# A change to a kernel

A Trainium2 kernel in Tile for eight cores. Each change is traced through the code before it is run; then its result is given, and at the end why.

## The inputs

From the reference program:

~~~python
kernel_name = 'mk_xattn_ffn_d1_seqx_r2_be86ed'
~~~

The reference program's inputs, by name, type and shape, before any split over the cores:

~~~text
x: bfloat16 [2, 2048, 512]
ctx_1024: bfloat16 [2, 77, 512]
mask_Bx1x1xS2_ff1: bfloat16 [2, 1, 1, 77]
L0_xattn_wq: bfloat16 [512, 512]
L0_xattn_bq: bfloat16 [512]
L0_xattn_wk: bfloat16 [512, 512]
L0_xattn_bk: bfloat16 [512]
L0_xattn_wv: bfloat16 [512, 512]
L0_xattn_bv: bfloat16 [512]
L0_xattn_wo: bfloat16 [512, 512]
L0_xattn_bo: bfloat16 [512]
L0_ffn_w_q: bfloat16 [512, 2048]
L0_ffn_bn_gamma: bfloat16 [2048]
L0_ffn_bn_beta: bfloat16 [2048]
L0_ffn_keys: bfloat16 [8, 128, 2, 128]
L0_ffn_down_embed: bfloat16 [16384, 512]
L0_ffn_up_embed: bfloat16 [16384, 512]
~~~

## The kernel

This version passes the check below. Parts that the changes do not touch are left out, as marked.

~~~python
import concourse.bass as bass
import concourse.tile as tile
from concourse import mybir
F32 = mybir.dt.float32
F32R = mybir.dt.float32r
BF = mybir.dt.bfloat16
U16 = mybir.dt.uint16
U32 = mybir.dt.uint32
ALU = mybir.AluOpType
ACT = mybir.ActivationFunctionType
AX = mybir.AxisListType
GROUPS = [list(range(8))]
def input_shard_spec():
    return {
        "x": ("core_a", ("core_b", "hbm"), None),
        "ctx_1024": ("core_a", None, None),
        "mask_Bx1x1xS2_ff1": ("core_a", None, None, None),
    }
def kernel(tc, ins, outs):
    nc = tc.nc
    x_d = ins["x"][0]
    ctx_d = ins["ctx_1024"][0]
# ... lines 23 to 25 left out
    NT, H, S2 = 4, 16, 77
    ND = 320
    HSLOT = 22
    from contextlib import ExitStack
    with ExitStack() as st:
        cp = st.enter_context(tc.sbuf_pool(name="const", bufs=1))
        wk = st.enter_context(tc.sbuf_pool(name="work", bufs=2))
        ps = st.enter_context(tc.psum_pool(name="ps", bufs=1))
        big = st.enter_context(tc.sbuf_pool(name="big", bufs=1))
        class At:
            def __init__(self, start, end):
                self.o, self.end = start, end
            def tile(self, shape, dt, name, **kw):
                n = 1
                for v in shape[1:]:
                    n *= v
                n = -(-n * {BF: 2, U16: 2}.get(dt, 4) // 32) * 32
                t = big.tile(shape, dt, name=name, tag=name, offset=self.o)
                self.o += n
                assert self.o <= self.end, (name, self.o, self.end)
                return t
        GEND = 128 * ND * 2
        SOFF = GEND + HSLOT * 4 * ND * 2
        XOFF = SOFF + 3 * 4096
        HEND = XOFF
        ap = At(GEND, SOFF - 16384)
        sa = At(SOFF, HEND)
        def over(shape, dt, name, offset):
            return big.tile(shape, dt, name=name, tag=name, offset=offset)
        QOFF, KOFF = 32768, 65536
        cnt = [0, 0]
        def psA(shape, dt=F32):
            cnt[0] += 1
            if cnt[0] % 5 < 3:
                return ps.tile(shape, dt, name="psA", tag="psA", bufs=3)
            return ps.tile(shape, dt, name="psG", tag="psG", bufs=2)
        def psB(shape, dt=F32):
            return ps.tile(shape, dt, name="psB", tag="psB", bufs=2)
        nc.scalar.preload_act_table_set("natural_log_exp_and_others")
        x_sb = over([128, NT, 512], BF, "x_sb", XOFF)
        xv = x_d.rearrange("(j p) d -> p j d", p=128)
        nc.sync.dma_start(out=x_sb[:, 0:2, :], in_=xv[:, 0:2, :])
        ctx_sb = ap.tile([S2, 512], BF, name="ctx_sb")
        nc.scalar.dma_start(out=ctx_sb[:], in_=ctx_d)
        nc.sync.dma_start(out=x_sb[:, 2:4, :], in_=xv[:, 2:4, :])
        dn_own = over([128, 16, 512], BF, "dn_own", KOFF)
        dT_own = over([128, 16, 4, 128], BF, "dT_own", SOFF - 16384)
        wqf = over([128, 4, 2048], F32R, "wqf", 0)
        W = {}
        rzo = ap.o
        for n in ("wk", "wq", "wv", "wo"):
            W[n] = ap.tile([128, 4, 512], BF, name=n)
        def loadw(n, e):
            e.dma_start(out=W[n][:], in_=ins["L0_xattn_" + n].rearrange("(k p) e -> p k e", p=128))
# ... lines 80 to 86 left out
        rows = ap.tile([40, 128], BF, name="rows")
# ... lines 88 to 91 left out
        brow = ap.tile([1, 2, 512], BF, name="brow")
        mrep = ap.tile([128, S2], BF, name="mrep")
        nc.scalar.dma_start(out=mrep[:], in_=mask_d[0, 0, 0, :].partition_broadcast(128))
        mcol = ap.tile([S2, 1], BF, name="mcol")
# ... lines 96 to 103 left out
        keys_sb = ap.tile([128, 8, 256], BF, name="keys_sb")
        nc.sync.dma_start(out=keys_sb[:], in_=ins["L0_ffn_keys"].rearrange("h k p d -> k h (p d)"))
        ident = cp.tile([128, 128], BF, name="ident")
        nc.gpsimd.memset(ident[:], 1.0)
        nc.gpsimd.affine_select(out=ident[:], in_=ident[:], pattern=[[-1, 128]], compare_op=ALU.is_equal, fill=0.0, base=0, channel_multiplier=1)
        ones = cp.tile([128, 128], BF, name="ones")
        nc.vector.memset(ones[:], 1.0)
        epst = cp.tile([128, 1], F32, name="epst")
        nc.vector.memset(epst[:], 1e-5)
        iota8 = cp.tile([128, 8], F32, name="iota8")
        nc.gpsimd.iota(iota8[:], pattern=[[1, 8]], base=0, channel_multiplier=0, allow_small_or_imprecise_dtypes=True)
        nm = ap.tile([128, NT, 128], BF, name="nm")
        nc.gpsimd.memset(nm[:], 0.0)
        identf = cp.tile([128, 128], F32, name="identf")
        nc.gpsimd.tensor_copy(identf[:], ident[:])
        selc = ap.tile([128, 4], F32, name="selc")
        nc.vector.tensor_reduce(selc[:], ident[:].rearrange("p (q g) -> p g q", g=32)[:, 0:4, :], axis=AX.X, op=ALU.add)
        sel = ap.tile([128, 4, S2], BF, name="sel")
        nc.vector.tensor_copy(sel[:], selc[:].unsqueeze(2).to_broadcast([128, 4, S2]))
        def ln_stats(mv, j, xin):
            st6 = wk.tile([128, 6], F32, name="st6", bufs=4)
            nc.vector.bn_stats(st6[:], xin)
            nc.vector.bn_aggr(mv[:, j, :], st6[:])
        def ln_rstd(rs, mv):
            nc.scalar.activation(rs, mv, ACT.Ln, bias=epst[:])
            nc.scalar.activation(rs, rs, ACT.Exp, scale=-0.5)
        def psX(hf, shape, dt=F32):
            if hf:
                return ps.tile(shape, dt, name="psG", tag="psG", bufs=2)
            return ps.tile(shape, dt, name="psA", tag="psA", bufs=3)
        SC = 32.0 ** -0.5
        colT = cp.tile([128, 40], F32, name="colT")
        mv1 = ap.tile([128, NT, 2], F32, name="mv1")
        rs1 = ap.tile([128, NT], F32, name="rs1")
        xnT = ap.tile([128, 4, 512], BF, name="xnT")
        qT = ap.tile([128, 4, 512], BF, name="qT")
        mb = ap.tile([128, S2], BF, name="mb")
        mcb = ap.tile([S2, 1], BF, name="mcb")
        mcf = ap.tile([S2, 1], F32, name="mcf")
        ctxT = ap.tile([128, 4, S2], BF, name="ctxT")
        kT = ap.tile([128, 4, S2], BF, name="kT")
        v_sb = ap.tile([S2, 512], BF, name="v_sb")
        def ln1(jj):
            for j in (2 * jj, 2 * jj + 1):
                ln_stats(mv1, j, x_sb[:, j, :])
            ln_rstd(rs1[:, 2 * jj:2 * jj + 2], mv1[:, 2 * jj:2 * jj + 2, 1])
            for j in (2 * jj, 2 * jj + 1):
                xn = sa.tile([128, 512], BF, name="xn%d" % j)
                nc.vector.tensor_scalar(xn[:], x_sb[:, j, :], mv1[:, j, 0:1], rs1[:, j:j + 1], ALU.subtract, ALU.mult)
                pt = psB([128, 4, 128], BF)
                for k in range(4):
                    nc.tensor.transpose(pt[:, k, :], xn[:, k * 128:(k + 1) * 128], ident[:])
                (nc.vector.tensor_copy if j % 2 else nc.scalar.copy)(xnT[:, :, j * 128:(j + 1) * 128], pt[:])
        def qhalf(hf):
            cs = slice(256 * hf, 256 * hf + 256)
            for mm in range(2):
                pq = psX(hf, [128, 2, 256])
                for m in range(2):
                    for k in range(4):
                        nc.tensor.matmul(pq[:, m, :], W["wq"][:, k, (2 * mm + m) * 128:(2 * mm + m + 1) * 128], xnT[:, k, cs], start=(k == 0), stop=(k == 3))
                for m in range(2):
                    c = 32 + 2 * mm + m
                    if m:
                        nc.scalar.activation(qT[:, 2 * mm + m, cs], pq[:, m, :], ACT.Identity, scale=SC, bias=colT[:, c:c + 1])
                    else:
                        nc.vector.tensor_scalar(qT[:, 2 * mm + m, cs], pq[:, m, :], SC, colT[:, c:c + 1], ALU.mult, ALU.add)
        ln1(0)
        pg = psB([128, 40], BF)
        nc.tensor.transpose(pg[:], rows[:], ident[:40, :40])
        nc.vector.tensor_copy(colT[:], pg[:])
        nc.vector.tensor_scalar(colT[:, 32:36], colT[:, 32:36], SC, None, ALU.mult)
        nc.vector.tensor_scalar(mb[:], mrep[:], 1.0, 1.0e9, ALU.subtract, ALU.mult)
        pt = psB([128, 4, S2 + 1], BF)
        for k in range(4):
            nc.tensor.transpose(pt[:, k, :S2], ctx_sb[:, k * 128:(k + 1) * 128], ident[:S2, :S2])
        nc.vector.tensor_copy(ctxT[:], pt[:, :, :S2])
        pk = psB([128, 4, S2])
        for m in range(4):
            for k in range(4):
                nc.tensor.matmul(pk[:, m, :], W["wk"][:, k, m * 128:(m + 1) * 128], ctxT[:, k, :], start=(k == 0), stop=(k == 3))
        for m in range(4):
            nc.vector.tensor_scalar(kT[:, m, :], pk[:, m, :], colT[:, 36 + m:37 + m], None, ALU.add)
        qhalf(0)
        ln1(1)
        nc.vector.tensor_scalar(mcb[:], mcol[:], 1.0, 1.0e9, ALU.subtract, ALU.mult)
        nc.vector.tensor_copy(mcf[:], mcb[:])
        nmT = ap.tile([128, 512], BF, name="nmT")
        def rowmax(hf):
            for j in (2 * hf, 2 * hf + 1):
                for q in range(4):
                    pq = psX(hf, [128, 4, S2])
                    r = slice(32 * q, 32 * q + 32)
                    nc.tensor.matmul(pq[:], ones[32 * q:32 * q + 1, :], mb[32 * q:32 * q + 1, :].unsqueeze(1).to_broadcast([1, 4, S2]), start=True, stop=False)
                    for g in range(4):
                        nc.tensor.matmul(pq[:, g, :], qT[r, g, j * 128:(j + 1) * 128], kT[r, g, :], start=False, stop=(g == 3))
                    nc.vector.tensor_reduce(nm[:, j, 32 * q:32 * q + 4], pq[:], axis=AX.X, op=ALU.max, negate=True)
                pt = psB([128, 128], BF)
                nc.tensor.transpose(pt[:], nm[:, j, :], ident[:])
                nc.scalar.copy(nmT[:, j * 128:(j + 1) * 128], pt[:])
        aT = over([S2, 2, 4, 4, 256], BF, "aT", QOFF + 16384)
        cT = sa.tile([128, 4, 512], BF, name="cT")
        def exps(hf):
            cs = slice(256 * hf, 256 * hf + 256)
            for gp_ in range(2):
                for q in range(4):
                    r = slice(32 * q, 32 * q + 32)
                    pq = psX(hf, [S2, 2, 256])
                    for g in range(2):
                        nc.tensor.matmul(pq[:, g, :], kT[r, 2 * gp_ + g, :], qT[r, 2 * gp_ + g, cs], start=True, stop=False)
                        nc.tensor.matmul(pq[:, g, :], sel[r, 2 * gp_ + g, :], nmT[r, cs], start=False, stop=True)
                    nc.scalar.activation(aT[:, hf, q, 2 * gp_:2 * gp_ + 2, :], pq[:], ACT.Exp, bias=mcf[:])
        def context(hf):
            cs = slice(256 * hf, 256 * hf + 256)
            for gp_ in range(2):
                pc, pz = psB([128, 2, 256]), psB([128, 2, 256])
                for q in range(4):
                    nc.tensor.matmul(pz[32 * q:32 * q + 32, :, :], ones[:S2, :32], aT[:, hf, q, 2 * gp_:2 * gp_ + 2, :], start=True, stop=True)
                for q in range(4):
                    for g in range(2):
                        h = 4 * (2 * gp_ + g) + q
                        nc.tensor.matmul(pc[32 * q:32 * q + 32, g, :], v_sb[:, h * 32:h * 32 + 32], aT[:, hf, q, 2 * gp_ + g, :], start=True, stop=True)
                rz = over([128, 2, 256], F32, "rz%d%d" % (hf, gp_), rzo + 2048 * (2 * hf + gp_))
                nc.scalar.activation(rz[:], pz[:], ACT.Ln)
                nc.scalar.activation(rz[:], rz[:], ACT.Exp, scale=-1.0)
                nc.vector.tensor_tensor(cT[:, 2 * gp_:2 * gp_ + 2, cs], pc[:], rz[:], ALU.mult)
        x1 = cp.tile([128, NT, 512], BF, name="x1")
        x2g = cp.tile([128, 2, 512], BF, name="x2g")
        x2T = over([128, 4, 512], F32R, "x2T", KOFF + 8192)
        x2Tb = cp.tile([128, 4, ND], BF, name="x2Tb")
        mv2 = cp.tile([128, NT, 2], F32, name="mv2")
        rs2 = cp.tile([128, NT], F32, name="rs2")
        def x2half(hf):
            pos = {}
            for j in (2 * hf, 2 * hf + 1):
                po = psX(hf, [128, 512])
                pos[j] = po
                nc.tensor.matmul(po[:], ident[:], x_sb[:, j, :], start=True, stop=False)
                nc.tensor.matmul(po[:], ones[0:1, :], brow[:, 1, :], start=False, stop=False)
                for k in range(4):
                    nc.tensor.matmul(po[:], cT[:, k, j * 128:(j + 1) * 128], W["wo"][:, k, :], start=False, stop=(k == 3))
                ln_stats(mv2, j, po[:])
                ln_rstd(rs2[:, j:j + 1], mv2[:, j, 1:2])
                x2f = over([128, 512], F32, "x2f%d" % j, rzo + 2048 * j)
                nc.vector.tensor_scalar(x2f[:], po[:], mv2[:, j, 0:1], rs2[:, j:j + 1], ALU.subtract, ALU.mult)
                pt = psX(hf, [128, 4, 128])
                for k in range(4):
                    nc.tensor.transpose(pt[:, k, :], x2f[:, k * 128:(k + 1) * 128], identf[:])
                (nc.vector.tensor_copy if j % 2 else nc.scalar.copy)(x2T[:, :, j * 128:(j + 1) * 128], pt[:])
                nc.scalar.copy(x1[:, j, :], po[:])
                if j == 0:
                    nc.scalar.copy(x2g[:, 0, :], x2f[:])
                if j == 1:
                    nc.scalar.copy(x2g[64:128, 1, :], x2f[64:128, :])
                    nc.sync.dma_start(out=x2g[0:64, 1, :], in_=x2g[64:128, 1, :])
            if hf:
                nc.vector.tensor_copy(x2Tb[:, :, 64:320], x2T[:, :, 256:512])
            else:
                nc.vector.tensor_copy(x2Tb[:, :, 0:64], x2T[:, :, 128:192])
        rowmax(0)
        pv = psB([S2, 512])
        for k in range(4):
            nc.tensor.matmul(pv[:], ctxT[:, k, :], W["wv"][:, k, :], start=(k == 0), stop=False)
        nc.tensor.matmul(pv[:], ones[0:1, :S2], brow[:, 0, :], start=False, stop=True)
        nc.scalar.copy(v_sb[:], pv[:])
        qhalf(1)
        dT_all = nc.dram_tensor("dT_all", [4, 8, 128, 2048], BF)
        for i in range(0, 16, 2):
            pt = ps.tile([128, 2, 4, 128], BF, name="acc", tag="acc", bufs=1)
            for ii in range(2):
                for k in range(4):
                    nc.tensor.transpose(pt[:, ii, k, :], dn_own[:, i + ii, k * 128:(k + 1) * 128], ident[:])
            (nc.vector.tensor_copy if i % 4 else nc.scalar.copy)(dT_own[:, i:i + 2, :, :], pt[:])
        def send_dT(cc, sem, i, n):
            c, f = i // 4, (i % 4) * 512
            cc.remote_dma_broadcast_einops(dT_all[c][:, :, f:f + 512 * n], dT_own[:, i:i + n, :, :].rearrange("p i k e -> p (i k e)"), remote_sem=sem, repeat="R p f -> S R p f")
            return lambda: cc.wait_inc(sem, 16, acquire=[dT_all[c][:, :, f:f + 512 * n]])
        with tc.collective(replica_groups=GROUPS, shared_outs=[dT_all[0], dT_all[1]], sems=4, stream="dT") as cc:
            for w in [send_dT(cc, cc.sems[i], 2 * i, 2) for i in range(4)]:
                w()
        exps(0)
        rowmax(1)
        context(0)
        exps(1)
        x2half(0)
        context(1)
        x2half(1)
        for k in range(4):
            nc.gpsimd.tensor_copy(wqf[:, k, :], wqb[:, k, :])
        keysT = over([128, 16, 128], F32R, "keysT", KOFF)
        for p in range(2):
            for hh in range(2):
                pt = psB([128, 4, 128], BF)
                for h in range(4):
                    nc.tensor.transpose(pt[:, h, :], keys_sb[:, hh * 4 + h, p * 128:(p + 1) * 128], ident[:])
                nc.vector.tensor_copy(keysT[:, p * 8 + hh * 4:p * 8 + hh * 4 + 4, :], pt[:])
        q2 = big.tile([128, 16, 512], F32R, name="q2", tag="q2", offset=QOFF)
        bnA = cp.tile([128, 16], F32, name="bnA")
        bnB = cp.tile([128, 16], F32, name="bnB")
        halves = [list(range(4)) + list(range(8, 12)), list(range(4, 8)) + list(range(12, 16))]
        allsts = []
        def bn(hh):
            av = allsts[hh][:].rearrange("p r (e o s) -> p e r o s", o=2, s=3)
            tm = wk.tile([128, 8, 8, 2], F32, name="tm", bufs=1)
            s1 = wk.tile([128, 8], F32, name="s1")
            s2 = wk.tile([128, 8], F32, name="s2")
            s3 = wk.tile([128, 8], F32, name="s3")
            mm = wk.tile([128, 8], F32, name="mm")
            yy = wk.tile([128, 8], F32, name="yy")
            iy = wk.tile([128, 8], U32, name="iy")
            nc.vector.tensor_reduce(s1[:], av[:, :, :, :, 1], axis=AX.XY, op=ALU.add)
            nc.vector.tensor_tensor(tm[:], av[:, :, :, :, 1], av[:, :, :, :, 1], ALU.mult)
            nc.vector.tensor_reduce(s3[:], av[:, :, :, :, 2], axis=AX.XY, op=ALU.add)
            nc.vector.tensor_reduce(s2[:], tm[:], axis=AX.XY, op=ALU.add)
            nc.vector.tensor_scalar(s1[:], s1[:], 1.0 / 16, None, ALU.mult)
            nc.vector.scalar_tensor_tensor(s2[:], s2[:], 256.0, s3[:], ALU.mult, ALU.add)
            nc.vector.tensor_tensor(mm[:], s1[:], s1[:], ALU.mult)
            nc.vector.scalar_tensor_tensor(s2[:], s2[:], 1.0 / 4096, mm[:], ALU.mult, ALU.subtract)
            nc.vector.tensor_scalar(s2[:], s2[:], 0.0, 1e-5, ALU.max, ALU.add)
            nc.vector.tensor_scalar(iy[:], s2[:].bitcast(U32), 1, None, ALU.logical_shift_right)
            nc.vector.tensor_scalar(yy[:].bitcast(U32), iy[:], -1.0, float(0x5F3759DF), ALU.mult, ALU.add)
            for _ in range(3):
                nc.vector.tensor_tensor(mm[:], yy[:], yy[:], ALU.mult)
                nc.vector.scalar_tensor_tensor(mm[:], mm[:], -0.5, s2[:], ALU.mult, ALU.mult)
                nc.vector.scalar_tensor_tensor(yy[:], mm[:], 1.5, yy[:], ALU.add, ALU.mult)
            for p in range(2):
                sl = slice(p * 8 + hh * 4, p * 8 + hh * 4 + 4)
                v4 = slice(p * 4, p * 4 + 4)
                nc.vector.tensor_tensor(bnA[:, sl], yy[:, v4], colT[:, sl], ALU.mult)
                nc.vector.tensor_tensor(bnB[:, sl], s1[:, v4], bnA[:, sl], ALU.mult)
                nc.vector.tensor_tensor(bnB[:, sl], colT[:, 16 + p * 8 + hh * 4:16 + p * 8 + hh * 4 + 4], bnB[:, sl], ALU.subtract)
        ks = over([128, 16, 128], F32R, "ks", KOFF + 8192)
        bcol = cp.tile([128, 16], F32R, name="bcol")
        brow2 = over([1, 16, 128], F32R, "brow2", 0)
        onesr = over([1, 128], F32R, "onesr", 8192)
        def norm(hh):
            nc.vector.tensor_copy(bcol[:, hh * 4:hh * 4 + 4], bnB[:, hh * 4:hh * 4 + 4])
            nc.vector.tensor_copy(bcol[:, 8 + hh * 4:8 + hh * 4 + 4], bnB[:, 8 + hh * 4:8 + hh * 4 + 4])
            for i, e in enumerate(halves[hh]):
                if i % 2:
                    nc.scalar.activation(ks[:, e, :], keysT[:, e, :], ACT.Identity, scale=bnA[:, e:e + 1])
                else:
                    nc.vector.tensor_scalar(ks[:, e, :], keysT[:, e, :], bnA[:, e:e + 1], None, ALU.mult)
        def bias_rows():
            nc.scalar.copy(onesr[:], ones[0:1, :])
            for p in range(2):
                for hh in range(2):
                    pq = ps.tile([1, 4, 128], F32, name="psA", tag="psA", bufs=3)
                    e0 = p * 8 + hh * 4
                    for h in range(4):
                        nc.tensor.matmul(pq[:, h, :], bcol[:, e0 + h:e0 + h + 1], keysT[:, e0 + h, :], start=True, stop=True)
                    nc.scalar.copy(brow2[:, e0:e0 + 4, :], pq[:])
        for hh in range(2):
            stats = cp.tile([128, 8, 6], F32, name="stats%d" % hh)
            allst = over([128, 8, 48], F32, "allst%d" % hh, XOFF + 1536 * hh)
            allsts.append(allst)
            for i, e in enumerate(halves[hh]):
                pq = psA([128, 512])
                for k in range(4):
                    nc.tensor.matmul(pq[:], wqf[:, k, e * 128:(e + 1) * 128], x2T[:, k, :], start=(k == 0), stop=(k == 3))
                nc.vector.bn_stats(stats[:, i, :], pq[:])
                nc.scalar.copy(q2[:, e, :], pq[:])
                if hh and i == 3:
                    bn(0)
            with tc.collective(replica_groups=GROUPS, shared_outs=[allst[:]], sems=1) as cc:
                (recv,) = cc.sems
                cc.remote_dma_broadcast_einops(allst[:], stats[:].rearrange("p e s -> p (e s)"), remote_sem=recv, repeat="R p f -> S p R f")
                cc.wait_inc(recv, 16, acquire=[allst[:]])
        norm(0)
        idx_all = cp.tile([128, 2, 64], U32, name="idx_all")
        dups = [cp.tile([128, 3, 128], F32, name="dup%d" % j) for j in range(NT)]
        def sims(j, hh, p):
            pq = ps.tile([128, 4, 128], F32, name="psA", tag="psA", bufs=3)
            e0 = p * 8 + hh * 4
            if j:
                nc.tensor.matmul(pq[:], onesr[:], brow2[:, e0:e0 + 4, :], start=True, stop=False)
            for h in range(4):
                e = e0 + h
                nc.tensor.matmul(pq[:, h, :], q2[:, e, j * 128:(j + 1) * 128], ks[:, e, :], start=not j, stop=False if not j else h == 3)
                if not j:
                    nc.tensor.matmul(pq[:, h, :], bcol[:, e:e + 1].to_broadcast([128, 128]), keysT[:, e, :], start=False, stop=True)
            return pq
        def maxes(pq, m8, i8, p):
            for h in range(4):
                nc.vector.max(m8[:, p, h, :], pq[:, h, :])
                nc.vector.max_index(i8[:, p, h, :], m8[:, p, h, :], pq[:, h, :])
                yield 0.4, 0
        def m8i8():
            return wk.tile([128, 2, 4, 8], F32, name="m8"), wk.tile([128, 2, 4, 8], U16, name="i8")
        def decode(j, hh, m8, i8):
            if8 = wk.tile([128, 2, 4, 8], F32, name="if8")
            nc.vector.tensor_copy(if8[:], i8[:])
            asc = wk.tile([128, 4, 8, 8], F32, name="asc")
            nc.vector.tensor_tensor(asc[:], m8[:, 0].unsqueeze(3).to_broadcast([128, 4, 8, 8]),
                                    m8[:, 1].unsqueeze(2).to_broadcast([128, 4, 8, 8]), ALU.add)
            s8 = wk.tile([128, 4, 8], F32, name="s8")
            p8 = wk.tile([128, 32], U16, name="p8")
            for h in range(4):
                av = asc[:, h].rearrange("p i j -> p (i j)")
                nc.vector.max(s8[:, h, :], av)
                nc.vector.max_index(p8[:, h * 8:h * 8 + 8], s8[:, h, :], av)
                if h % 2:
                    yield 0.5, 0
            pij = wk.tile([128, 2, 32], U16, name="pij")
            nc.vector.tensor_scalar(pij[:, 0, :], p8[:], 3, None, ALU.logical_shift_right)
            nc.vector.tensor_scalar(pij[:, 1, :], p8[:], 7, None, ALU.bitwise_and)
            pf = wk.tile([128, 2, 32], F32, name="pf")
            nc.vector.tensor_copy(pf[:], pij[:])
            eq = wk.tile([128, 64, 8], F32, name="eq")
            nc.vector.tensor_tensor(eq[:], pf[:].rearrange("p i s -> p (i s)").unsqueeze(2).to_broadcast([128, 64, 8]),
                                    iota8[:].unsqueeze(1).to_broadcast([128, 64, 8]), ALU.is_equal)
            yield 0.9, 0
            eqv = eq[:].rearrange("p (h s) k -> p h s k", s=8)
            nc.vector.tensor_tensor(eqv, eqv, if8[:].rearrange("p i h k -> p (i h) k").unsqueeze(2).to_broadcast([128, 8, 8, 8]), ALU.mult)
            dp = dups[j]
            nc.vector.tensor_reduce(dp[:, 0:2, hh * 32:hh * 32 + 32], eq[:].rearrange("p (i s) k -> p i s k", i=2), axis=AX.X, op=ALU.add)
            if j < 2:
                nc.vector.scalar_tensor_tensor(idx_all[:, j, hh * 32:hh * 32 + 32], dp[:, 0, hh * 32:hh * 32 + 32], 128.0, dp[:, 1, hh * 32:hh * 32 + 32], ALU.mult, ALU.add)
            yield 1.3, 0
            th = wk.tile([128, 4, 8], F32, name="th")
            t3 = wk.tile([128, 4, 8], F32, name="t3")
            nc.vector.tensor_tensor(th[:], s8[:], s8[:, :, 0:1].to_broadcast([128, 4, 8]), ALU.subtract)
            nc.scalar.activation(th[:], th[:], ACT.Tanh, scale=0.5)
            nc.vector.tensor_scalar(t3[:], th[:], -1.0, 1.0, ALU.mult, ALU.add)
            yield 0.2, 0
            nc.vector.reciprocal(t3[:], t3[:])
            nc.vector.scalar_tensor_tensor(th[:], th[:], 1.0, t3[:], ALU.add, ALU.mult)
            ssum = wk.tile([128, 4], F32, name="ssum")
            nc.vector.tensor_reduce(ssum[:], th[:], axis=AX.X, op=ALU.add)
            nc.vector.reciprocal(ssum[:], ssum[:])
            nc.vector.tensor_tensor(dp[:, 2, hh * 32:hh * 32 + 32].rearrange("p (h k) -> p h k", k=8), th[:], ssum[:].unsqueeze(2).to_broadcast([128, 4, 8]), ALU.mult)
        m8, i8 = m8i8()
        for p in range(2):
# ... lines 436 to 439 left out
        gp = st.enter_context(tc.sbuf_pool(name="gath", bufs=4))
        oh = st.enter_context(tc.sbuf_pool(name="oneh", bufs=2))
        o_sb = over([128, NT, 512], BF, "o_sb", XOFF)
        identz = cp.tile([128, 128], BF, name="identz")
        nc.gpsimd.memset(identz[:], 0.0)
        nc.gpsimd.tensor_tensor(identz[:, 64:128], ident[:, 0:64], ident[:, 64:128], ALU.add)
        iotaM = cp.tile([128, 128, 8], BF, name="iotaM")
        nc.gpsimd.iota(iotaM[:], pattern=[[1, 128], [0, 8]], base=0, channel_multiplier=0, allow_small_or_imprecise_dtypes=True)
        idxr = cp.tile([128, 32], U32, name="idxr")
        gater = cp.tile([128, 32], F32, name="gater")
        G = over([128, 128, ND], BF, "G", 0)
        GS = 8
        NG = 12
        acc = {}
        def group(g):
            if g < 8:
                return g * GS, idx_all[:, 0, :], dups[0][:, 2, :], x2g[:, 0, :], ident, 0, g == 0, g == 7
            return (g - 8) * GS, idxr[:], gater[:], x2g[:, 1, :], identz, 1, g == 8, g == 11
        gds, gus, hvs, avs, dgs = {}, {}, {}, {}, {}
        def gather(n):
            g, k = n // 16, n % 16
            s0, idx = group(g)[:2]
            if k < 8:
                t = gp.tile([128, 512], BF, name="gd", bufs=5)
                src = wd_d
                gds[n] = t
            else:
                t = gp.tile([128, 512], BF, name="gu", bufs=8)
# ... lines 468 to 471 left out
        def dot(n):
            g, k = n // 16, n % 16
            if k == 0:
                hvs[g] = wk.tile([128, GS], F32, name="hv")
            scr = gp.tile([128, 512], BF, name="scr", bufs=3)
            if k % 2:
                nc.vector.tensor_tensor_reduce(scr[:], gds.pop(n)[:], group(g)[3], 1.0, 0.0, ALU.mult, ALU.add, hvs[g][:, k:k + 1])
                return
            nc.vector.tensor_tensor(scr[:], gds.pop(n)[:], group(g)[3], ALU.mult)
            nc.scalar.activation(scr[:], scr[:], ACT.Identity, accum_out=hvs[g][:, k:k + 1])
        def act_g(g):
            avs[g] = wk.tile([128, GS], F32, name="av_")
            nc.scalar.activation(avs[g][:], hvs[g][:], ACT.Gelu_apprx_tanh)
        def av_g(g):
            s0, _, gates = group(g)[:3]
            nc.vector.tensor_tensor(avs[g][:], avs[g][:], gates[:, s0:s0 + GS], ALU.mult)
        def diag(g, k):
            dg = gp.tile([128, 128], BF, name="dg", bufs=4)
            nc.scalar.activation(dg[:], group(g)[4][:], ACT.Identity, scale=avs[g][:, k:k + 1])
            dgs[g, k] = dg
        def mm_up(g, k):
            _, _, _, _, _, a, first, last = group(g)
            if first and k == 0:
                acc[a] = ps.tile([128, 512], F32, name="acc", tag="acc", bufs=1)
            nc.tensor.matmul(acc[a][:], dgs.pop((g, k))[:], gus.pop(16 * g + 8 + k)[:], start=(first and k == 0), stop=(last and k == 7))
            if last and k == 7:
                r = slice(0, 128) if a == 0 else slice(64, 128)
                nc.vector.tensor_tensor(o_sb[r, a, :], acc[a][r, :], x1[r, a, :], ALU.add)
        def gate(j, nt, t0):
            dp = dups[j]
            nc.vector.tensor_copy(dp[:, :, 64:128], dp[:, :, 0:64])
            pt = ps.tile([128, 3, 128], F32, name="psG", tag="psG", bufs=2)
# ... lines 504 to 506 left out
            S = oh.tile([128, 3, 64], BF, name="S")
# ... lines 508 to 512 left out
            for p0 in range(0, hn + 8, 8):
                if p0 < hn:
                    U = oh.tile([128, 128, 8], BF, name="U")
                    V = oh.tile([128, 128, 8], BF, name="V")
# ... lines 517 to 522 left out
                if prev is not None:
                    for q in range(2):
                        pgs = [ps.tile([128, 4, 128], F32, name="psG", tag="psG", bufs=2) for a in range(2)]
# ... lines 526 to 562 left out
        def stream(name):
            ns[0] += 1
            return over([128, 4, 512], BF, "%s%d" % (name, ns[0]), SOFF + 4096 * (ns[0] % 3))
        def hidden(i):
            c, r = chunks[i]
            dT = stream("dT")
            nc.sync.dma_start(out=dT[:].rearrange("p i e -> p (i e)"), in_=dT_all[c, r])
            h = over([128, 4, ND], BF, "H%d" % i, GEND + (i % HSLOT) * 4 * ND * 2)
            for il in range(4):
                ph = psB([128, ND])
                for k in range(4):
                    nc.tensor.matmul(ph[:], dT[:, il, k * 128:(k + 1) * 128], x2Tb[:, k, :], start=(k == 0), stop=(k == 3))
                nc.scalar.activation(h[:, il, :], ph[:], ACT.Gelu_apprx_tanh)
                yield 0.66
            Hc[i] = h
        accs = []
        def upload(i):
            c, r = chunks[i]
            up = stream("up")
            ix0 = r * 16 + c * 4
            nc.sync.dma_start(out=up[:], in_=wu_d[ix0 * 128:(ix0 + 4) * 128, :].rearrange("(i p) d -> p i d", p=128))
            return up
        def gated(i):
            c, r = chunks[i]
            ix0 = r * 16 + c * 4
            nc.vector.tensor_tensor(Hc[i][:], Hc[i][:], G[:, ix0:ix0 + 4, :], ALU.mult)
        def pe_led():
# ... lines 590 to 593 left out
            accs.extend(ps.tile([128, ND], F32, name="psA", tag="psA", bufs=3) for m in range(3))
            accs.append(ps.tile([128, ND], F32, name="psG", tag="psG", bufs=2))
# ... lines 596 to 606 left out
        ENG = mybir.EngineType
        with tc.manual_schedule(engines={ENG.Pool}):
# ... lines 609 to 631 left out
            def at(n, fn, *a):
                events.setdefault(n, []).append((fn, a))
# ... lines 634 to 670 left out
        def send(j):
            with tc.collective(replica_groups=GROUPS, shared_outs=[every[:, j]], sems=1) as cc:
                (recv,) = cc.sems
                cc.remote_dma_broadcast_einops(every[:, j], o_sb[:, j, :], remote_sem=recv, repeat="R p f -> S p R f")
                cc.wait_inc(recv, 16, acquire=[every[:, j]])
            for a in range(2):
                (nc.scalar if a else nc.sync).dma_start(out=out[a].rearrange("(r j p) d -> j p r d", j=NT, p=128)[j], in_=every[:, j, a * 4:a * 4 + 4, :])
# ... lines 678 to 685 left out
~~~

## The check

Each version is built for the chip and then run in the instruction-level simulator with its race detector on. The run must end, and the outputs must be finite and agree with the reference within bounds. A version can fail by a data race, a semaphore race, a deadlock, NaN or inf, wrong values, a read of memory that it has not written, or a refusal by the build. The simulator fills memory that was never written with NaN and refuses most reads of bytes that still belong to an earlier tile. Tile gives a tile its slot at its first write; tiles of one tag take their slots in the order in which the code first writes them, while other ready work may be reordered; a deadlock over slots is found when the kernel is built.

## Change 1, to the kernel above

~~~diff
--- before.py
+++ after.py
@@ -120,6 +120,9 @@
         nc.vector.tensor_reduce(selc[:], ident[:].rearrange("p (q g) -> p g q", g=32)[:, 0:4, :], axis=AX.X, op=ALU.add)
         sel = ap.tile([128, 4, S2], BF, name="sel")
         nc.vector.tensor_copy(sel[:], selc[:].unsqueeze(2).to_broadcast([128, 4, S2]))
+        ENG = mybir.EngineType
+        ms = ExitStack()
+        ms.enter_context(tc.manual_schedule(engines={ENG.PE, ENG.DVE, ENG.Activation}))
         def ln_stats(mv, j, xin):
             st6 = wk.tile([128, 6], F32, name="st6", bufs=4)
             nc.vector.bn_stats(st6[:], xin)
@@ -143,159 +146,206 @@
         ctxT = ap.tile([128, 4, S2], BF, name="ctxT")
         kT = ap.tile([128, 4, S2], BF, name="kT")
         v_sb = ap.tile([S2, 512], BF, name="v_sb")
-        def ln1(jj):
-            for j in (2 * jj, 2 * jj + 1):
-                ln_stats(mv1, j, x_sb[:, j, :])
-            ln_rstd(rs1[:, 2 * jj:2 * jj + 2], mv1[:, 2 * jj:2 * jj + 2, 1])
-            for j in (2 * jj, 2 * jj + 1):
-                xn = sa.tile([128, 512], BF, name="xn%d" % j)
-                nc.vector.tensor_scalar(xn[:], x_sb[:, j, :], mv1[:, j, 0:1], rs1[:, j:j + 1], ALU.subtract, ALU.mult)
-                pt = psB([128, 4, 128], BF)
-                for k in range(4):
-                    nc.tensor.transpose(pt[:, k, :], xn[:, k * 128:(k + 1) * 128], ident[:])
-                (nc.vector.tensor_copy if j % 2 else nc.scalar.copy)(xnT[:, :, j * 128:(j + 1) * 128], pt[:])
-        def qhalf(hf):
-            cs = slice(256 * hf, 256 * hf + 256)
-            for mm in range(2):
-                pq = psX(hf, [128, 2, 256])
-                for m in range(2):
-                    for k in range(4):
-                        nc.tensor.matmul(pq[:, m, :], W["wq"][:, k, (2 * mm + m) * 128:(2 * mm + m + 1) * 128], xnT[:, k, cs], start=(k == 0), stop=(k == 3))
-                for m in range(2):
-                    c = 32 + 2 * mm + m
-                    if m:
-                        nc.scalar.activation(qT[:, 2 * mm + m, cs], pq[:, m, :], ACT.Identity, scale=SC, bias=colT[:, c:c + 1])
-                    else:
-                        nc.vector.tensor_scalar(qT[:, 2 * mm + m, cs], pq[:, m, :], SC, colT[:, c:c + 1], ALU.mult, ALU.add)
-        ln1(0)
-        pg = psB([128, 40], BF)
-        nc.tensor.transpose(pg[:], rows[:], ident[:40, :40])
-        nc.vector.tensor_copy(colT[:], pg[:])
-        nc.vector.tensor_scalar(colT[:, 32:36], colT[:, 32:36], SC, None, ALU.mult)
-        nc.vector.tensor_scalar(mb[:], mrep[:], 1.0, 1.0e9, ALU.subtract, ALU.mult)
-        pt = psB([128, 4, S2 + 1], BF)
-        for k in range(4):
-            nc.tensor.transpose(pt[:, k, :S2], ctx_sb[:, k * 128:(k + 1) * 128], ident[:S2, :S2])
-        nc.vector.tensor_copy(ctxT[:], pt[:, :, :S2])
-        pk = psB([128, 4, S2])
-        for m in range(4):
-            for k in range(4):
-                nc.tensor.matmul(pk[:, m, :], W["wk"][:, k, m * 128:(m + 1) * 128], ctxT[:, k, :], start=(k == 0), stop=(k == 3))
-        for m in range(4):
-            nc.vector.tensor_scalar(kT[:, m, :], pk[:, m, :], colT[:, 36 + m:37 + m], None, ALU.add)
-        qhalf(0)
-        ln1(1)
-        nc.vector.tensor_scalar(mcb[:], mcol[:], 1.0, 1.0e9, ALU.subtract, ALU.mult)
-        nc.vector.tensor_copy(mcf[:], mcb[:])
         nmT = ap.tile([128, 512], BF, name="nmT")
-        def rowmax(hf):
-            for j in (2 * hf, 2 * hf + 1):
-                for q in range(4):
-                    pq = psX(hf, [128, 4, S2])
-                    r = slice(32 * q, 32 * q + 32)
-                    nc.tensor.matmul(pq[:], ones[32 * q:32 * q + 1, :], mb[32 * q:32 * q + 1, :].unsqueeze(1).to_broadcast([1, 4, S2]), start=True, stop=False)
-                    for g in range(4):
-                        nc.tensor.matmul(pq[:, g, :], qT[r, g, j * 128:(j + 1) * 128], kT[r, g, :], start=False, stop=(g == 3))
-                    nc.vector.tensor_reduce(nm[:, j, 32 * q:32 * q + 4], pq[:], axis=AX.X, op=ALU.max, negate=True)
-                pt = psB([128, 128], BF)
-                nc.tensor.transpose(pt[:], nm[:, j, :], ident[:])
-                nc.scalar.copy(nmT[:, j * 128:(j + 1) * 128], pt[:])
         aT = over([S2, 2, 4, 4, 256], BF, "aT", QOFF + 16384)
         cT = sa.tile([128, 4, 512], BF, name="cT")
-        def exps(hf):
-            cs = slice(256 * hf, 256 * hf + 256)
-            for gp_ in range(2):
-                for q in range(4):
-                    r = slice(32 * q, 32 * q + 32)
-                    pq = psX(hf, [S2, 2, 256])
-                    for g in range(2):
-                        nc.tensor.matmul(pq[:, g, :], kT[r, 2 * gp_ + g, :], qT[r, 2 * gp_ + g, cs], start=True, stop=False)
-                        nc.tensor.matmul(pq[:, g, :], sel[r, 2 * gp_ + g, :], nmT[r, cs], start=False, stop=True)
-                    nc.scalar.activation(aT[:, hf, q, 2 * gp_:2 * gp_ + 2, :], pq[:], ACT.Exp, bias=mcf[:])
-        def context(hf):
-            cs = slice(256 * hf, 256 * hf + 256)
-            for gp_ in range(2):
-                pc, pz = psB([128, 2, 256]), psB([128, 2, 256])
-                for q in range(4):
-                    nc.tensor.matmul(pz[32 * q:32 * q + 32, :, :], ones[:S2, :32], aT[:, hf, q, 2 * gp_:2 * gp_ + 2, :], start=True, stop=True)
-                for q in range(4):
-                    for g in range(2):
-                        h = 4 * (2 * gp_ + g) + q
-                        nc.tensor.matmul(pc[32 * q:32 * q + 32, g, :], v_sb[:, h * 32:h * 32 + 32], aT[:, hf, q, 2 * gp_ + g, :], start=True, stop=True)
-                rz = over([128, 2, 256], F32, "rz%d%d" % (hf, gp_), rzo + 2048 * (2 * hf + gp_))
-                nc.scalar.activation(rz[:], pz[:], ACT.Ln)
-                nc.scalar.activation(rz[:], rz[:], ACT.Exp, scale=-1.0)
-                nc.vector.tensor_tensor(cT[:, 2 * gp_:2 * gp_ + 2, cs], pc[:], rz[:], ALU.mult)
         x1 = cp.tile([128, NT, 512], BF, name="x1")
         x2g = cp.tile([128, 2, 512], BF, name="x2g")
         x2T = over([128, 4, 512], F32R, "x2T", KOFF + 8192)
         x2Tb = cp.tile([128, 4, ND], BF, name="x2Tb")
         mv2 = cp.tile([128, NT, 2], F32, name="mv2")
         rs2 = cp.tile([128, NT], F32, name="rs2")
-        def x2half(hf):
-            pos = {}
-            for j in (2 * hf, 2 * hf + 1):
-                po = psX(hf, [128, 512])
-                pos[j] = po
-                nc.tensor.matmul(po[:], ident[:], x_sb[:, j, :], start=True, stop=False)
-                nc.tensor.matmul(po[:], ones[0:1, :], brow[:, 1, :], start=False, stop=False)
+        xns = {}
+        def xn(j):
+            xns[j] = sa.tile([128, 512], BF, name="xn%d" % j)
+            nc.vector.tensor_scalar(xns[j][:], x_sb[:, j, :], mv1[:, j, 0:1], rs1[:, j:j + 1], ALU.subtract, ALU.mult)
+        def xnt(j, copy):
+            pt = psB([128, 4, 128], BF)
+            for k in range(4):
+                nc.tensor.transpose(pt[:, k, :], xns[j][:, k * 128:(k + 1) * 128], ident[:])
+            copy(xnT[:, :, j * 128:(j + 1) * 128], pt[:])
+        def qhalf(hf, mm, dve):
+            cs = slice(256 * hf, 256 * hf + 256)
+            pq = psX(hf, [128, 2, 256])
+            for m in range(2):
                 for k in range(4):
-                    nc.tensor.matmul(po[:], cT[:, k, j * 128:(j + 1) * 128], W["wo"][:, k, :], start=False, stop=(k == 3))
-                ln_stats(mv2, j, po[:])
-                ln_rstd(rs2[:, j:j + 1], mv2[:, j, 1:2])
-                x2f = over([128, 512], F32, "x2f%d" % j, rzo + 2048 * j)
-                nc.vector.tensor_scalar(x2f[:], po[:], mv2[:, j, 0:1], rs2[:, j:j + 1], ALU.subtract, ALU.mult)
-                pt = psX(hf, [128, 4, 128])
-                for k in range(4):
-                    nc.tensor.transpose(pt[:, k, :], x2f[:, k * 128:(k + 1) * 128], identf[:])
-                (nc.vector.tensor_copy if j % 2 else nc.scalar.copy)(x2T[:, :, j * 128:(j + 1) * 128], pt[:])
-                nc.scalar.copy(x1[:, j, :], po[:])
-                if j == 0:
-                    nc.scalar.copy(x2g[:, 0, :], x2f[:])
-                if j == 1:
-                    nc.scalar.copy(x2g[64:128, 1, :], x2f[64:128, :])
-                    nc.sync.dma_start(out=x2g[0:64, 1, :], in_=x2g[64:128, 1, :])
-            if hf:
-                nc.vector.tensor_copy(x2Tb[:, :, 64:320], x2T[:, :, 256:512])
-            else:
-                nc.vector.tensor_copy(x2Tb[:, :, 0:64], x2T[:, :, 128:192])
-        rowmax(0)
-        pv = psB([S2, 512])
-        for k in range(4):
-            nc.tensor.matmul(pv[:], ctxT[:, k, :], W["wv"][:, k, :], start=(k == 0), stop=False)
-        nc.tensor.matmul(pv[:], ones[0:1, :S2], brow[:, 0, :], start=False, stop=True)
-        nc.scalar.copy(v_sb[:], pv[:])
-        qhalf(1)
+                    nc.tensor.matmul(pq[:, m, :], W["wq"][:, k, (2 * mm + m) * 128:(2 * mm + m + 1) * 128], xnT[:, k, cs], start=(k == 0), stop=(k == 3))
+            for m in range(2):
+                c = 32 + 2 * mm + m
+                if m and dve:
+                    nc.vector.tensor_scalar(qT[:, 2 * mm + m, cs], pq[:, m, :], SC, colT[:, c:c + 1], ALU.mult, ALU.add)
+                else:
+                    nc.scalar.activation(qT[:, 2 * mm + m, cs], pq[:, m, :], ACT.Identity, scale=SC, bias=colT[:, c:c + 1])
+        def rowmax(j, q):
+            pq = psX(j // 2, [128, 4, S2])
+            r = slice(32 * q, 32 * q + 32)
+            nc.tensor.matmul(pq[:], ones[32 * q:32 * q + 1, :], mb[32 * q:32 * q + 1, :].unsqueeze(1).to_broadcast([1, 4, S2]), start=True, stop=False)
+            for g in range(4):
+                nc.tensor.matmul(pq[:, g, :], qT[r, g, j * 128:(j + 1) * 128], kT[r, g, :], start=False, stop=(g == 3))
+            nc.vector.tensor_reduce(nm[:, j, 32 * q:32 * q + 4], pq[:], axis=AX.X, op=ALU.max, negate=True)
+        def nmt(j):
+            pt = psB([128, 128], BF)
+            nc.tensor.transpose(pt[:], nm[:, j, :], ident[:])
+            nc.scalar.copy(nmT[:, j * 128:(j + 1) * 128], pt[:])
+        def exps(hf, gp_, q):
+            cs = slice(256 * hf, 256 * hf + 256)
+            r = slice(32 * q, 32 * q + 32)
+            pq = psX(hf, [S2, 2, 256])
+            for g in range(2):
+                nc.tensor.matmul(pq[:, g, :], kT[r, 2 * gp_ + g, :], qT[r, 2 * gp_ + g, cs], start=True, stop=False)
+                nc.tensor.matmul(pq[:, g, :], sel[r, 2 * gp_ + g, :], nmT[r, cs], start=False, stop=True)
+            nc.scalar.activation(aT[:, hf, q, 2 * gp_:2 * gp_ + 2, :], pq[:], ACT.Exp, bias=mcf[:])
+        def context(hf, gp_):
+            cs = slice(256 * hf, 256 * hf + 256)
+            pz, pc = psB([128, 2, 256]), psB([128, 2, 256])
+            for q in range(4):
+                nc.tensor.matmul(pz[32 * q:32 * q + 32, :, :], ones[:S2, :32], aT[:, hf, q, 2 * gp_:2 * gp_ + 2, :], start=True, stop=True)
+            rz = over([128, 2, 256], F32, "rz%d%d" % (hf, gp_), rzo + 2048 * (2 * hf + gp_))
+            nc.scalar.activation(rz[:], pz[:], ACT.Ln)
+            nc.scalar.activation(rz[:], rz[:], ACT.Exp, scale=-1.0)
+            for q in range(4):
+                for g in range(2):
+                    h = 4 * (2 * gp_ + g) + q
+                    nc.tensor.matmul(pc[32 * q:32 * q + 32, g, :], v_sb[:, h * 32:h * 32 + 32], aT[:, hf, q, 2 * gp_ + g, :], start=True, stop=True)
+            nc.vector.tensor_tensor(cT[:, 2 * gp_:2 * gp_ + 2, cs], pc[:], rz[:], ALU.mult)
+        pos, x2fs = {}, {}
+        def xres(j):
+            pos[j] = psX(j // 2, [128, 512])
+            nc.tensor.matmul(pos[j][:], ident[:], x_sb[:, j, :], start=True, stop=False)
+            nc.tensor.matmul(pos[j][:], ones[0:1, :], brow[:, 1, :], start=False, stop=False)
+        def xwo(j):
+            for k in range(4):
+                nc.tensor.matmul(pos[j][:], cT[:, k, j * 128:(j + 1) * 128], W["wo"][:, k, :], start=False, stop=(k == 3))
+            ln_stats(mv2, j, pos[j][:])
+            ln_rstd(rs2[:, j:j + 1], mv2[:, j, 1:2])
+        def x2norm(j):
+            x2fs[j] = over([128, 512], F32, "x2f%d" % j, rzo + 2048 * j)
+            nc.vector.tensor_scalar(x2fs[j][:], pos[j][:], mv2[:, j, 0:1], rs2[:, j:j + 1], ALU.subtract, ALU.mult)
+        def x2t(j, copy):
+            pt = psB([128, 4, 128])
+            for k in range(4):
+                nc.tensor.transpose(pt[:, k, :], x2fs[j][:, k * 128:(k + 1) * 128], identf[:])
+            copy(x2T[:, :, j * 128:(j + 1) * 128], pt[:])
         dT_all = nc.dram_tensor("dT_all", [4, 8, 128, 2048], BF)
-        for i in range(0, 16, 2):
+        def downT(i, copy):
             pt = ps.tile([128, 2, 4, 128], BF, name="acc", tag="acc", bufs=1)
             for ii in range(2):
                 for k in range(4):
-                    nc.tensor.transpose(pt[:, ii, k, :], dn_own[:, i + ii, k * 128:(k + 1) * 128], ident[:])
-            (nc.vector.tensor_copy if i % 4 else nc.scalar.copy)(dT_own[:, i:i + 2, :, :], pt[:])
+                    nc.tensor.transpose(pt[:, ii, k, :], dn_own[:, 2 * i + ii, k * 128:(k + 1) * 128], ident[:])
+            copy(dT_own[:, 2 * i:2 * i + 2, :, :], pt[:])
         def send_dT(cc, sem, i, n):
             c, f = i // 4, (i % 4) * 512
             cc.remote_dma_broadcast_einops(dT_all[c][:, :, f:f + 512 * n], dT_own[:, i:i + n, :, :].rearrange("p i k e -> p (i k e)"), remote_sem=sem, repeat="R p f -> S R p f")
             return lambda: cc.wait_inc(sem, 16, acquire=[dT_all[c][:, :, f:f + 512 * n]])
+        keysT = over([128, 16, 128], F32R, "keysT", KOFF)
+        def keyst(p, hh):
+            pt = psB([128, 4, 128], BF)
+            for h in range(4):
+                nc.tensor.transpose(pt[:, h, :], keys_sb[:, hh * 4 + h, p * 128:(p + 1) * 128], ident[:])
+            nc.vector.tensor_copy(keysT[:, p * 8 + hh * 4:p * 8 + hh * 4 + 4, :], pt[:])
+        V, A = nc.vector.tensor_copy, nc.scalar.copy
+        for j in range(4):
+            ln_stats(mv1, j, x_sb[:, j, :])
+            if j % 2:
+                ln_rstd(rs1[:, j - 1:j + 1], mv1[:, j - 1:j + 1, 1])
+        nc.vector.tensor_scalar(mb[:], mrep[:], 1.0, 1.0e9, ALU.subtract, ALU.mult)
+        xn(0)
+        xn(1)
+        pg = psB([128, 40], BF)
+        nc.tensor.transpose(pg[:], rows[:], ident[:40, :40])
+        pt = psB([128, 4, S2 + 1], BF)
+        for k in range(4):
+            nc.tensor.transpose(pt[:, k, :S2], ctx_sb[:, k * 128:(k + 1) * 128], ident[:S2, :S2])
+        nc.vector.tensor_copy(colT[:], pg[:])
+        nc.vector.tensor_copy(ctxT[:], pt[:, :, :S2])
+        nc.vector.tensor_scalar(colT[:, 32:36], colT[:, 32:36], SC, None, ALU.mult)
+        xnt(0, A)
+        xnt(1, V)
+        xn(2)
+        xn(3)
+        pk = ps.tile([128, 4, S2], F32, name="acc", tag="acc", bufs=1)
+        for m in range(4):
+            for k in range(4):
+                nc.tensor.matmul(pk[:, m, :], W["wk"][:, k, m * 128:(m + 1) * 128], ctxT[:, k, :], start=(k == 0), stop=(k == 3))
+        for m in range(4):
+            nc.vector.tensor_scalar(kT[:, m, :], pk[:, m, :], colT[:, 36 + m:37 + m], None, ALU.add)
+        qhalf(0, 0, True)
+        qhalf(0, 1, True)
+        xnt(2, A)
+        xnt(3, A)
+        nc.vector.tensor_scalar(mcb[:], mcol[:], 1.0, 1.0e9, ALU.subtract, ALU.mult)
+        nc.vector.tensor_copy(mcf[:], mcb[:])
+        for q in range(4):
+            rowmax(0, q)
+            if q == 1:
+                downT(0, A)
+        qhalf(1, 0, False)
+        rowmax(1, 0)
+        nmt(0)
+        for q in range(1, 4):
+            rowmax(1, q)
+        qhalf(1, 1, False)
+        nmt(1)
+        downT(1, A)
         with tc.collective(replica_groups=GROUPS, shared_outs=[dT_all[0], dT_all[1]], sems=4, stream="dT") as cc:
-            for w in [send_dT(cc, cc.sems[i], 2 * i, 2) for i in range(4)]:
+            arr = [send_dT(cc, cc.sems[i], 2 * i, 2) for i in range(2)]
+            for q in range(4):
+                exps(0, 0, q)
+                rowmax(2, q)
+            pv = psB([S2, 512])
+            for k in range(4):
+                nc.tensor.matmul(pv[:], ctxT[:, k, :], W["wv"][:, k, :], start=(k == 0), stop=False)
+            nc.tensor.matmul(pv[:], ones[0:1, :S2], brow[:, 0, :], start=False, stop=True)
+            nc.vector.tensor_copy(v_sb[:], pv[:])
+            nmt(2)
+            for q in range(4):
+                exps(0, 1, q)
+                rowmax(3, q)
+            nmt(3)
+            downT(2, V)
+            downT(3, V)
+            arr += [send_dT(cc, cc.sems[i], 2 * i, 2) for i in range(2, 4)]
+            for q in range(4):
+                exps(1, 0, q)
+            context(0, 0)
+            for q in range(4):
+                exps(1, 1, q)
+            context(0, 1)
+            xres(0)
+            xwo(0)
+            xres(1)
+            xwo(1)
+            context(1, 0)
+            downT(4, V)
+            x2norm(0)
+            x2norm(1)
+            context(1, 1)
+            x2t(0, A)
+            x2t(1, V)
+            for j in (0, 1):
+                nc.scalar.copy(x1[:, j, :], pos[j][:])
+            xres(2)
+            xres(3)
+            xwo(2)
+            xwo(3)
+            downT(5, V)
+            x2norm(2)
+            x2norm(3)
+            x2t(2, A)
+            x2t(3, V)
+            downT(6, V)
+            downT(7, V)
+            for i in range(4):
+                keyst(i // 2, i % 2)
+            for j in (2, 3):
+                nc.scalar.copy(x1[:, j, :], pos[j][:])
+            nc.scalar.copy(x2g[:, 0, :], x2fs[0][:])
+            nc.scalar.copy(x2g[64:128, 1, :], x2fs[1][64:128, :])
+            nc.sync.dma_start(out=x2g[0:64, 1, :], in_=x2g[64:128, 1, :])
+            for w in arr:
                 w()
-        exps(0)
-        rowmax(1)
-        context(0)
-        exps(1)
-        x2half(0)
-        context(1)
-        x2half(1)
         for k in range(4):
             nc.gpsimd.tensor_copy(wqf[:, k, :], wqb[:, k, :])
-        keysT = over([128, 16, 128], F32R, "keysT", KOFF)
-        for p in range(2):
-            for hh in range(2):
-                pt = psB([128, 4, 128], BF)
-                for h in range(4):
-                    nc.tensor.transpose(pt[:, h, :], keys_sb[:, hh * 4 + h, p * 128:(p + 1) * 128], ident[:])
-                nc.vector.tensor_copy(keysT[:, p * 8 + hh * 4:p * 8 + hh * 4 + 4, :], pt[:])
         q2 = big.tile([128, 16, 512], F32R, name="q2", tag="q2", offset=QOFF)
         bnA = cp.tile([128, 16], F32, name="bnA")
         bnB = cp.tile([128, 16], F32, name="bnB")
@@ -339,7 +389,7 @@
             nc.vector.tensor_copy(bcol[:, hh * 4:hh * 4 + 4], bnB[:, hh * 4:hh * 4 + 4])
             nc.vector.tensor_copy(bcol[:, 8 + hh * 4:8 + hh * 4 + 4], bnB[:, 8 + hh * 4:8 + hh * 4 + 4])
             for i, e in enumerate(halves[hh]):
-                if i % 2:
+                if i % 2 and hh:
                     nc.scalar.activation(ks[:, e, :], keysT[:, e, :], ACT.Identity, scale=bnA[:, e:e + 1])
                 else:
                     nc.vector.tensor_scalar(ks[:, e, :], keysT[:, e, :], bnA[:, e:e + 1], None, ALU.mult)
@@ -362,13 +412,16 @@
                     nc.tensor.matmul(pq[:], wqf[:, k, e * 128:(e + 1) * 128], x2T[:, k, :], start=(k == 0), stop=(k == 3))
                 nc.vector.bn_stats(stats[:, i, :], pq[:])
                 nc.scalar.copy(q2[:, e, :], pq[:])
-                if hh and i == 3:
+                if hh and i == 5:
                     bn(0)
+                    norm(0)
+                if not hh and i == 3:
+                    nc.vector.tensor_copy(x2Tb[:, :, 0:64], x2T[:, :, 128:192])
+                    nc.vector.tensor_copy(x2Tb[:, :, 64:320], x2T[:, :, 256:512])
             with tc.collective(replica_groups=GROUPS, shared_outs=[allst[:]], sems=1) as cc:
                 (recv,) = cc.sems
                 cc.remote_dma_broadcast_einops(allst[:], stats[:].rearrange("p e s -> p (e s)"), remote_sem=recv, repeat="R p f -> S p R f")
                 cc.wait_inc(recv, 16, acquire=[allst[:]])
-        norm(0)
         idx_all = cp.tile([128, 2, 64], U32, name="idx_all")
         dups = [cp.tile([128, 3, 128], F32, name="dup%d" % j) for j in range(NT)]
         def sims(j, hh, p):
@@ -437,6 +490,7 @@
                 pass
         for _ in decode(0, 0, m8, i8):
             pass
+        ms.close()
         gp = st.enter_context(tc.sbuf_pool(name="gath", bufs=4))
         oh = st.enter_context(tc.sbuf_pool(name="oneh", bufs=2))
         o_sb = over([128, NT, 512], BF, "o_sb", XOFF)
~~~

### Trace

1. The diff, hunk by hunk.
 - Hunk 1 opens `tc.manual_schedule(engines={ENG.PE, ENG.DVE, ENG.Activation})`; `ms.close()` comes after the first `decode`. PE, DVE and ACT keep written order between these points.
 - Hunk 2 splits `ln1`, `qhalf`, `rowmax`, `exps`, `context`, `x2half` into small pieces and interleaves them. It touches tags psA (3), psG (2), psB (2), acc (1), overlays `rz`, `x2f`, `x2T`, `keysT`, `cT`, `xn`, and the four semaphores of stream "dT". `downT(i)` replaces the loop over `dn_own`.
 - Hunk 3 puts all of `ks` for `hh=0` on DVE.
 - Hunk 4 moves `norm(0)` inside the `hh=1` loop at `i == 5` and both `x2Tb` copies to `hh=0`, `i == 3`.
 - Hunk 5 adds `ms.close()`.

2. PSUM count: 3 + 2 + 2 + 1 = 8 tiles, one bank each, the eight banks of the Trainium skill's PSUM page. `pk` moves from psB to acc: 4*77*4 = 1232 bytes, inside 2 KiB. `pt` in `x2t` moves to psB: 4*128*4 = 2048 bytes, exactly one bank. Both fit.

3. Can psB jam early under fixed order? `pg` takes slot 0 and the `ctx` transpose slot 1; the DVE copies of both follow, needing only those PE writes. `xnt(0, A)` then takes slot 0 and `xnt(1, V)` slot 1. DVE has already been given `xn(0)` and `xn(1)`. No reader stands behind its own successor, so this part flows.

4. Can psA or psG jam? `pos[0]` and `pos[1]` hold two of three psA slots until the `x1` copies. Between `xres(0)` and those copies no further psA tile is written. `pos[2]` and `pos[3]` hold both psG slots, and until their `x1` copies only psB and acc tiles are written. On tags alone there is no cycle.

5. `rz` and `x2f` share `rzo + 2048 * n`. `x2f0` overlays `rz00` and `x2f1` overlays `rz01`, written after `context(0, 0)` and `context(0, 1)`; `x2f2` and `x2f3` overlay `rz10` and `rz11`, written after `context(1, 0)` and `context(1, 1)`. Under them are `wk` (first 4096 bytes) and `wq` (next 4096); their last readers are `pk` and `qhalf(1, 1)`, both earlier. The order holds. `cT` is now taken from `sa` before the `xn` tiles, so it sits at SOFF and they follow: 4096 + 4*1024 = 8192 of 12288 bytes.

6. The next place is `dn_own` against `x2T`. `dn_own` is `over([128, 16, 512], BF, "dn_own", KOFF)`: 16*512*2 = 16384 bytes, 65536 to 81920. `x2T` is at `KOFF + 8192`: 4*512*4 = 8192 bytes, 73728 to 81920. Row i of `dn_own` takes 1024 bytes, so `x2T` lies on rows 8 to 15. `keysT` lies on rows 0 to 7. Before the change, all eight pairs of `dn_own` were transposed in a loop written before `x2half(0)`, so the last read preceded the first `x2T` write.

7. What does the new order give? `downT(i)` reads rows 2i and 2i+1. First trip `downT(0)`: rows 0, 1. `downT(4, V)`: rows 8, 9, written before `x2norm(0)`. Then come `x2t(0, A)` and `x2t(1, V)`. After those come `xres(2)`, `xres(3)`, `xwo(2)`, `xwo(3)`, and only then `downT(5, V)` (rows 10, 11), with `downT(6, V)` and `downT(7, V)` (rows 12 to 15) later still. Thus the first `x2T` write is written ahead of three reads of `dn_own` in the same bytes.

8. Could disjoint bytes save it? `copy(x2T[:, :, j * 128:(j + 1) * 128], pt[:])` for j=0 writes 512 bytes at each of offsets 0, 2048, 4096 and 6144 in `x2T`, that is within rows 8, 10, 12 and 14. Rows 10, 12 and 14 are still unread. The collision is real in bytes, not only at tile granularity.

9. Could waiting resolve it? `x2T` gets its place at its first write, the ACT copy of `x2t(0, A)`, and that needs `dn_own` released, which comes after the PE transposes of `downT(7)`. ACT stops there. DVE stops next at the copy of `x2t(1, V)`, a write into the same `x2T`. PE goes on through `x2t(1)`, `xres(2)`, `xres(3)`, `xwo(2)`, `xwo(3)`; the last two need `cT`, whose last multiply precedes the stopped DVE copy. `downT(5)` gets the single acc slot, since the DVE copy of `downT(4)` is done. Its own copy, however, stands on DVE behind `x2t(1, V)`.

10. Following PE further: `x2t(2)` transposes `x2fs[2]`, made by `x2norm(2)` on DVE, which also stands behind the stopped copy. PE stops, and `downT(6)` and `downT(7)` are never reached; `downT(6)` would also need acc, still held by `downT(5)`. The cycle is: `x2T` copy, release of `dn_own`, `downT(7)` on PE, `x2norm(2)` on DVE, `x2T` copy on DVE. The manual schedule forbids DVE or PE from stepping around it.

11. The moved `norm(0)`: `ks` at `KOFF + 8192` overlays `x2T`, which the `hh=1` matmuls of i=6 and 7 still read. cnt is then 15 and 16, both psA; the earlier psA tiles have been read by bn_stats and the q2 copies through i=5. PE can issue both without DVE, so `ks` waits and then goes on. This one closes. The `x2Tb` copies also precede the `ks` write.

12. The collective: `arr` collects four waits on four semaphores, one broadcast each, with two slices of `dT_all[0]` and two of `dT_all[1]`. No semaphore is shared. These sends read `dT_own` rows 0 to 7 only, written by `downT(0)` to `downT(3)`, all before the cycle.

13. Weighing: the overlay of step 7 turns the order of a write and three reads round, and fixed order on ACT, DVE and PE makes the wait circular on every schedule. A clobbered read would need the placement to ignore the live `dn_own`, which is less likely. The forecast is a deadlock over the slot, found at the build.

Verdict before the run: it deadlocks (chance of passing: 4 in 100).

### Result

The version deadlocked.

~~~text
concourse.bass_interp.DeadlockException: Deadlock detected!
Tile onesr_825 (needed by I-1318, InstTensorCopy from kernel.py::397) is waiting for a slot of tag 'onesr' (without tag= or offset=, a tile's tag is its name) of pool 'big' (bufs=1); live tiles on the bytes of that tag's free slots: wqf_114.
Tile dT4_1171 (needed by I-1172, InstDMACopy from kernel.py::623) is waiting for a slot of tag 'dT4' (without tag= or offset=, a tile's tag is its name) of pool 'big' (bufs=1); live tiles on the bytes of that tag's free slots: dT1_1090.
Tile dT5_1247 (needed by I-1248, InstDMACopy from kernel.py::623) is waiting for a slot of tag 'dT5' (without tag= or offset=, a tile's tag is its name) of pool 'big' (bufs=1); live tiles on the bytes of that tag's free slots: dT2_1117.
Tile x2T_183 (needed by I-703, InstTensorCopy from kernel.py::228) is waiting for a slot of tag 'x2T' (without tag= or offset=, a tile's tag is its name) of pool 'big' (bufs=1); live tiles on the bytes of that tag's free slots: dn_own_112.
Tile dT6_1294 (needed by I-1295, InstDMACopy from kernel.py::623) is waiting for a slot of tag 'dT6' (without tag= or offset=, a tile's tag is its name) of pool 'big' (bufs=1); live tiles on the bytes of that tag's free slots: dT3_1144.
If tiles on the same bytes must be live at the same time, give one of them other bytes, for example with offset= or a larger ring window.
Core 0, ins I-710, InstTensorCopy from kernel.py::326 deadlocked waiting for instruction I-703, InstTensorCopy from kernel.py::228 to start in instruction I-710
Core 0, ins I-711, InstTensorCopy from kernel.py::326 deadlocked waiting for instruction I-710, InstTensorCopy from kernel.py::326 to start in instruction I-711
Core 0, ins I-723, InstBNStats from kernel.py::128 deadlocked waiting for instruction I-709, InstTensorCopy from kernel.py::228 to start in instruction I-723
[cut]
~~~

## Trying a fix

Steps 7 to 10 found this fault: `x2T_183`, needed by I-703 (line 228), is the `x2t(0, A)` write, and live `dn_own_112` still owes `downT(5)` to `downT(7)`. I-709 is the `x2t(1, V)` copy holding I-723, `xwo(2)`'s statistics. Those three calls must precede `x2t(0, A)`.

~~~diff
--- before.py
+++ after.py
@@ -321,4 +321,7 @@
             x2norm(1)
             context(1, 1)
+            downT(5, V)
+            downT(6, V)
+            downT(7, V)
             x2t(0, A)
             x2t(1, V)
@@ -329,11 +332,8 @@
             xwo(2)
             xwo(3)
-            downT(5, V)
             x2norm(2)
             x2norm(3)
             x2t(2, A)
             x2t(3, V)
-            downT(6, V)
-            downT(7, V)
             for i in range(4):
                 keyst(i // 2, i % 2)
~~~

All eight `dn_own` pairs are now transposed before the first `x2T` write, so its release needs nothing behind that write. The three moved calls share the one acc slot, but each DVE copy waits only for earlier work. PSUM and SBUF totals do not change. `keysT` still comes later, and `ks` over `x2T` closes as step 11 counted. The remaining risk is a hidden fault in left-out lines or in the moved `norm(0)`. Chance of passing: 85 in 100.

The patched version passed the check.

The run confirms that this order closes the wait; the patched version was not run on a chip. The patch cures the fault. It gives up the interleaving of three `downT` calls with the second half's work: they stand back to back on one `acc` slot. "Those three calls must precede `x2t(0, A)`" is too strong if read as the one repair, since other bytes for `x2T` would also part the pair.

## Why change 1 failed

By the check's text a tile gets its place at its first write, and by the message that write waits while an earlier tile on its bytes is live. Three `downT` calls that read the earlier tile were written after that write. Under `tc.manual_schedule` PE could reach the last two only after work of DVE that stood behind another write to `x2T`, so the wait could not end. Before the change the whole transpose loop stood before `x2half(0)`, and PE, DVE and ACT were not held to written order there.

On a chip. The build stops while the instructions are being ordered, so no program exists and nothing reaches a chip.

The trace in hindsight. The forecast was right. Steps 6 to 10 decided it: the overlay on rows 8 to 15, the three late `downT` calls, and the stop of ACT, DVE and then PE. The sums recount: 1232 bytes for `pk`, 8192 of 12288 in `sa`, `cnt` 15 and 16 for the last two trips. Step 13's doubt, a clobbered read in place of a wait, is settled: the placement honoured the live tile. Step 11's ordering of `norm(0)` and `ks` stands unchanged in the patched version, which passed.

To carry over. When code is interleaved under a fixed schedule, list the tiles that share bytes through `offset=` and check that no use of the earlier tile waits, through data, a slot or the fixed order of an engine, for the first write of the later one, counting all calls of a split loop. Writing the last use first, where the slots it needs also wait only for earlier work, is the simple way to ensure it. It is not the only one: `norm(0)` writes `ks` before the last matmuls that read `x2T`, and that wait ends because PE reaches them without `ks`.
